# A change to a kernel

A Trainium2 kernel in Tile for eight cores. Each change is traced through the code before it is run; then its result is given, and at the end why.

## The inputs

From the reference program:

~~~python
kernel_name = 'mk_hybrid_d1_jaxref_r8_5054dd'
~~~

The reference program's inputs, by name, type and shape, before any split over the cores:

~~~text
L0_attn_a_x: bfloat16 [16, 256, 128]
L0_attn_a_Wq: bfloat16 [128, 128]
L0_attn_a_bq: bfloat16 [128]
L0_attn_a_Wk: bfloat16 [128, 128]
L0_attn_a_bk: bfloat16 [128]
L0_attn_a_Wv: bfloat16 [128, 128]
L0_attn_a_bv: bfloat16 [128]
L0_attn_b_w_tor: bfloat16 [128, 128]
L0_attn_b_b_tor: bfloat16 [128]
L0_attn_b_in_proj_w: bfloat16 [384, 128]
L0_attn_b_in_proj_b: bfloat16 [384]
L0_attn_b_out_w: bfloat16 [128, 128]
L0_attn_b_out_b: bfloat16 [128]
L0_ffn_Wr: bfloat16 [128, 8]
L0_ffn_Wg: bfloat16 [8, 128, 512]
L0_ffn_Wu: bfloat16 [8, 128, 512]
L0_ffn_Wd: bfloat16 [8, 512, 128]
~~~

## The kernel

This version passes the check below.

~~~python
from contextlib import ExitStack
import ml_dtypes
import numpy as np
import concourse.bass as bass
import concourse.tile as tile
from concourse import mybir
F32 = mybir.dt.float32
BF = mybir.dt.bfloat16
HF = mybir.dt.float16
I32 = mybir.dt.int32
A = mybir.AluOpType
ACT = mybir.ActivationFunctionType
X = mybir.AxisListType.X
EPS = 1e-5
SC8 = 1.0 / float(np.sqrt(8.0))
DSC = 1.0 / float(np.sqrt(12.0))
def input_shard_spec():
    return {"L0_attn_a_x": (None, ("core_a", "core_b"), None)}
NA = 128 + 128 + 128
NBC = 512 + 512 + 512 + 512
def _consts():
    a = np.zeros((128, NA), np.float32)
    c = np.zeros((128, NBC), np.float32)
    ring = np.zeros((16, 16), np.float32)
    for i in range(16):
        ring[i, i] += 1.0
        ring[i, (i + 1) % 16] += 1.0
        ring[i, (i - 1) % 16] += 1.0
    seq = np.repeat(np.arange(16), 2)
    pos = np.tile(np.arange(2), 16)
    bias = np.where(pos[:, None] == pos[None, :], ring[seq][:, seq], -30000.0)
    for p in range(128):
        j = (p // 8) % 4
        a[p, 32 * j : 32 * j + 32] = 1.0
        c[p, 1024 + 32 * (p // 8) : 1024 + 32 * (p // 8) + 32] = 1.0
    a[0:32, 128:256] = np.tile(bias.T, (1, 4))
    a[:, 256:384] = np.eye(128)
    for t in range(4):
        for q in range(32):
            for b2 in range(2):
                c[32 * t + q, 1536 + 128 * (q // 8) + 64 * b2 + 16 * t + 8 * b2 + q % 8] = 1.0
    for p in range(128):
        n = p % 32
        if n < 8:
            t, b2 = divmod(n, 2)
            c[p, 128 * t + 64 * b2 : 128 * t + 64 * b2 + 64] = 1.0
    for jh in range(4):
        for i in range(4):
            o = 512 + 128 * jh + 32 * i
            c[0:32, o : o + 32] = np.eye(32)
            c[32 + 4 * jh + i, o : o + 32] = 1.0
    return a.astype(np.float16), c.astype(np.float16)
POOL_E = ()
EP = 3
LAG = 4
def kernel(tc, ins, outs):
    nc = tc.nc
    P = {k[3:]: v for k, v in ins.items()}
    x = P["attn_a_x"]
    out = outs[0]
    v, s, g, pe = nc.vector, nc.scalar, nc.gpsimd, nc.tensor
    with ExitStack() as es:
        cp = es.enter_context(tc.tile_pool(name="const", bufs=1))
        wk = es.enter_context(tc.tile_pool(name="work", bufs=2))
        ps = es.enter_context(tc.tile_pool(name="psum", bufs=1, space=bass.MemoryType.PSUM))
        NB = {"g": 3, "u": 2, "y": 1, "a0": 1, "a1": 1}
        def bank(tag, dt=F32):
            return ps.tile([128, 512 if dt == F32 else 1024], dt, name="b" + tag, tag=tag, bufs=NB[tag])
        def T(shape, dt=HF, name=None, pool=cp, **k):
            return pool.tile(shape, dt, name=name, **k)
        s.preload_act_table_set("natural_log_exp_and_others")
        xk = T([128, 8, 128], BF, name="xk")
        xr = x.rearrange("b p c -> (b p) c").rearrange("(t r) c -> r t c", r=128)
        nc.sync.dma_start(out=xk[:, 0:4], in_=xr[:, 0:4])
        nc.scalar.dma_start(out=xk[:, 4:8], in_=xr[:, 4:8])
        ca_np, cb_np = _consts()
        ca_d = nc.inline_tensor(ca_np, name="ca_in")
        cb_d = nc.inline_tensor(cb_np, name="cb_in")
        ca = T([128, NA], name="ca")
        cbt = T([128, NBC], name="cbt")
        nc.sync.dma_start(out=ca[:], in_=ca_d[:, :])
        mask4, mask16 = ca[:, 0:128], cbt[:, 1024:1536]
        BMT, I, IP = ca[:, 128:256], ca[:, 256:384], cbt[:, 1536:2048]
        SelA, KM = cbt[:, 0:512], cbt[:, 512:1024]
        pid = nc.partition_id(engines=[mybir.EngineType.PE, mybir.EngineType.SP])
        hb = pid % 2
        wq = T([128, 128], BF, name="wq")
        wkk = T([128, 128], BF, name="wkk")
        wv = T([128, 128], BF, name="wv")
        bq = T([128, 1], BF, name="bq")
        bv = T([128, 128], BF, name="bv")
        nc.scalar.dma_start(out=wq[:], in_=P["attn_a_Wq"][:, :])
        nc.scalar.dma_start(out=bq[:], in_=P["attn_a_bq"].rearrange("(a b) -> a b", b=1))
        nc.scalar.dma_start(out=wkk[:], in_=P["attn_a_Wk"][:, :])
        nc.scalar.dma_start(out=wv[:], in_=P["attn_a_Wv"][:, :])
        nc.sync.dma_start(out=cbt[:], in_=cb_d[:, :])
        nc.sync.dma_start(out=bv[:], in_=P["attn_a_bv"].rearrange("(a b) -> a b", a=1).to_broadcast((128, 128)))
        xo = T([128, 4, 128], BF, name="xo")
        for q in range(4):
            nc.sync.dma_start(out=xo[:, q, :], in_=x[:, bass.ds(hb * 32 + 8 * q, 8), :])
        wr = T([128, 8], BF, name="wr")
        nc.sync.dma_start(out=wr[:], in_=P["ffn_Wr"][:, :])
        Wg = T([128, 8, 512], BF, name="Wg")
        Wu = T([128, 8, 512], BF, name="Wu")
        Wd = T([128, 8, 4, 128], BF, name="Wd")
        for e in range(0, 8, 2):
            nc.sync.dma_start(out=Wg[:, e : e + 2, :], in_=P["ffn_Wg"][e : e + 2].rearrange("e c h -> c e h"))
            nc.sync.dma_start(out=Wu[:, e : e + 2, :], in_=P["ffn_Wu"][e : e + 2].rearrange("e c h -> c e h"))
            nc.sync.dma_start(out=Wd[:, e : e + 2], in_=P["ffn_Wd"][e : e + 2].rearrange("e (p i) c -> p e i c", i=4))
        wtor = T([128, 128], BF, name="wtor")
        win = T([128, 3, 128], BF, name="win")
        wout = T([128, 128], BF, name="wout")
        btor = T([128, 1], BF, name="btor")
        bin_ = T([128, 3], BF, name="bin_")
        bout = T([128, 128], BF, name="bout")
        nc.sync.dma_start(out=wtor[:], in_=P["attn_b_w_tor"][:, :])
        nc.sync.dma_start(out=win[:], in_=P["attn_b_in_proj_w"].rearrange("(a p) e -> p a e", p=128))
        nc.sync.dma_start(out=wout[:], in_=P["attn_b_out_w"][:, :])
        nc.sync.dma_start(out=btor[:], in_=P["attn_b_b_tor"].rearrange("(a b) -> a b", b=1))
        nc.sync.dma_start(out=bin_[:], in_=P["attn_b_in_proj_b"].rearrange("(a p) -> p a", p=128))
        nc.sync.dma_start(out=bout[:], in_=P["attn_b_out_b"].rearrange("(a b) -> a b", a=1).to_broadcast((128, 128)))
        MAGIC = float(0x5F3759DF - (1 << 22))
        mhalf = T([128, 1], F32, name="mhalf")
        g.memset(mhalf[:], -0.5)
        epst = T([128, 1], F32, name="epst")
        g.memset(epst[:], EPS)
        def ln_ops(xin, xn, n, nm, act=(), on_act=False):
            st = T([128, n, 6], F32, name="st" + nm)
            mv = T([128, n, 2], F32, name="mv" + nm)
            rs = T([128, n], F32, name="rs" + nm)
            hx = T([128, n], F32, name="hx" + nm)
            y = rs[:]
            stats = [lambda t=t: v.bn_stats(st[:, t, :], xin[:, t, :]) for t in range(n)]
            stats += [lambda t=t: v.bn_aggr(mv[:, t, :], st[:, t, :]) for t in range(n)]
            if on_act:
                root = [
                    lambda: s.activation(hx[:], mv[:, :, 1], ACT.Ln, bias=epst[:]),
                    lambda: s.activation(y, hx[:], ACT.Exp, scale=-0.5),
                ]
            elif n == 1:
                root = [
                    lambda: g.tensor_scalar(hx[:], mv[:, :, 1], EPS, None, A.add),
                    lambda: g.tensor_tensor(y, hx[:], mhalf[:], A.pow),
                ]
            norm = []
            if act:
                nb = T([128, n], F32, name="nb" + nm)
                root.append(lambda: v.scalar_tensor_tensor(nb[:], mv[:, :, 0], -1.0, y, A.mult, A.mult))
            for t in range(n):
                if t in act:
                    norm.append(lambda t=t: s.activation(xn[:, t, :], xin[:, t, :], ACT.Identity, bias=nb[:, t : t + 1], scale=rs[:, t : t + 1]))
                else:
                    norm.append(lambda t=t: v.tensor_scalar(xn[:, t, :], xin[:, t, :], mv[:, t, 0:1], rs[:, t : t + 1], A.subtract, A.mult))
            return stats, root, norm
        def emit(ops):
            for op in ops:
                op()
        def layernorm(xin, xn, n, nm, act=()):
            for ops in ln_ops(xin, xn, n, nm, act):
                emit(ops)
        xn = T([128, 8, 128], name="xna")
        xnT = T([128, 16, 64], name="xnTa")
        xnTf = xnT[:].rearrange("p b q -> p (b q)")
        kT = T([128, 16, 64], name="kTa")
        vz = T([128, 8, 2, 16, 9], name="vza")
        mA = [T([128, 4, 32], name="mA%d" % h) for h in range(2)]
        for h in range(2):
            g.memset(mA[h][:], 0.0)
        g.memset(vz[:].rearrange("p a b c d -> p (a b c d)"), 0.0)
        for b2 in range(2):
            g.memset(vz[64 * b2 : 64 * b2 + 64, :, b2, :, 8:9], 1.0)
        ENG = mybir.EngineType
        ms = ExitStack()
        ms.enter_context(tc.manual_schedule(engines={ENG.PE, ENG.Activation, ENG.DVE}))
        L = [ln_ops(xk[:, 4 * h : 4 * h + 4], xn[:, 4 * h : 4 * h + 4], 4, "k%d" % h, act=((1, 3), (3,))[h], on_act=True) for h in range(2)]
        def transposes(h):
            pt = bank("a%d" % h, HF)
            for t in range(4):
                pe.transpose(pt[:, 128 * t : 128 * t + 128], xn[:, 4 * h + t, :], I)
            return pt
        bqf = T([128, 1], F32, name="bqf")
        g.tensor_scalar(bqf[:], bq[:], SC8, None, A.mult)
        qT = T([128, 16, 32], name="qTa")
        Qa = T([128, 16, 4, 32], name="Qa")
        def xnt(h, pt):
            s.copy(xnTf[:, 512 * h : 512 * h + 256], pt[:, 0:256])
            v.tensor_copy(xnTf[:, 512 * h + 256 : 512 * h + 512], pt[:, 256:512])
        def keys(h):
            pk = bank("gu"[h])
            pe.matmul(pk[:], lhsT=wkk[:], rhs=xnTf[:, 512 * h : 512 * h + 512], start=True, stop=True)
            return pk
        def keysl(h, pk):
            s.copy(kT[:].rearrange("p b q -> p (b q)")[:, 512 * h : 512 * h + 512], pk[:])
        def queries(h):
            pq = bank("u")
            B = slice(8 * h, 8 * h + 8)
            pe.matmul(pq[:, 0:256].rearrange("p (b q) -> p b q", b=8), lhsT=wq[:], rhs=xnT[:, B, bass.ds(hb * 32, 32)], start=True, stop=True)
            s.activation(qT[:, B].rearrange("p a c -> p (a c)"), pq[:, 0:256], ACT.Identity, bias=bqf[:], scale=SC8)
        def masked(h):
            B = slice(8 * h, 8 * h + 8)
            v.tensor_tensor(Qa[:, B], qT[:, B].rearrange("p b (a q) -> p b a q", a=1).broadcast_to((128, 8, 4, 32)),
                            mask4.rearrange("p (a j q) -> p a j q", a=1, j=4).broadcast_to((128, 8, 4, 32)), A.mult)
        def values(h):
            pv = bank(("y", "a1")[h])
            for t in range(4):
                pe.matmul(pv[:, 128 * t : 128 * t + 128], lhsT=xnTf[:, 128 * (4 * h + t) : 128 * (4 * h + t) + 128], rhs=wv[:], start=True, stop=True)
            for b2 in range(2):
                s.copy(vz[64 * b2 : 64 * b2 + 64, 4 * h : 4 * h + 4, b2, :, 0:8],
                       pv[64 * b2 : 64 * b2 + 64, :].rearrange("p (t h d) -> p t h d", t=4, d=8))
        emit(L[0][0])
        emit(L[0][1][:2])
        emit(L[1][0][:3])
        emit(L[0][1][2:])
        emit(L[0][2])
        emit(L[1][0][3:])
        emit(L[1][1][:2])
        pt0 = transposes(0)
        xnt(0, pt0)
        emit(L[1][1][2:])
        pk0 = keys(0)
        queries(0)
        emit(L[1][2])
        keysl(0, pk0)
        pt1 = transposes(1)
        masked(0)
        xnt(1, pt1)
        pk1 = keys(1)
        queries(1)
        keysl(1, pk1)
        TG = (("a0", "g", "g", "g"), ("u", "u", "y", "a1"))
        AT = [T([128, 4, 4, 4, 32], name="ATa%d" % h) for h in range(2)]
        oa = [T([128, 2, 128], name="oa%d" % h) for h in range(2)]
        def rows(r):
            return slice(32 * r, 32 * r + 32)
        def scores(h):
            S = [bank(TG[h][r]) for r in range(4)]
            for b, r in [(b, r) for rr in ((0, 1), (2, 3)) for b in range(8) for r in rr]:
                if True:
                    pe.matmul(S[r][:, 64 * b : 64 * b + 64], lhsT=Qa[rows(r), 8 * h + b].rearrange("p j q -> p (j q)"),
                              rhs=kT[rows(r), 8 * h + b, :], start=True, stop=True, tile_position=(32 * r, 0))
            return S
        def maxima(h, S):
            for r in range(4):
                v.tensor_reduce(mA[h][:, r, 0:8], S[r][:].rearrange("p (b k) -> p b k", k=64), X, A.max, negate=True)
        mTs = [T([128, 128], name="mTa%d" % h) for h in range(2)]
        def probs_max(h):
            pt = bank(TG[h][0], HF)
            pe.transpose(pt[:, 0:128], mA[h][:].rearrange("p a b -> p (a b)"), I)
            s.copy(mTs[h][:], pt[:, 0:128])
        def probs(h):
            mT = mTs[h]
            S2 = [bank(TG[h][r]) for r in (1, 2, 3, 0)]
            for t in range(4):
                for r in range(4):
                    pe.matmul(S2[r][:, 128 * t : 128 * t + 128], lhsT=SelA[rows(r), 128 * t : 128 * t + 128], rhs=mT[rows(r), :],
                              start=(t == 0), stop=False, tile_position=(32 * r, 0), skip_group_check=True)
            for t in range(4):
                for b2 in range(2):
                    for r in range(4):
                        b = 8 * h + 2 * t + b2
                        pe.matmul(S2[r][64 * b2 : 64 * b2 + 64, 128 * t : 128 * t + 128], lhsT=kT[rows(r), b, :],
                                  rhs=Qa[rows(r), b].rearrange("p j q -> p (j q)"),
                                  start=False, stop=True, tile_position=(32 * r, 64 * b2), skip_group_check=True)
            for r in range(4):
                s.activation(AT[h][:, r].rearrange("p t j q -> p (t j q)"), S2[r][:], ACT.Exp)
        def mix(h):
            O = bank(TG[h][1])
            Ov = O[:, 0:288].rearrange("p (b h d) -> p b h d", b=2, d=9)
            for hh in range(16):
                for t in range(4):
                    pe.matmul(Ov[32 * t : 32 * t + 32, :, hh, :], lhsT=AT[h][:, hh // 4, t, hh % 4, :], rhs=vz[:, 4 * h + t, :, hh, :],
                              start=True, stop=True, tile_position=(0, 32 * t))
            rc = T([128, 2, 16, 1], F32, name="rc%d" % h)
            v.reciprocal(rc[:], Ov[:, :, :, 8:9])
            v.tensor_tensor(oa[h][:].rearrange("p b (h d) -> p b h d", d=8), Ov[:, :, :, 0:8], rc[:].broadcast_to((128, 2, 16, 8)), A.mult)
        xbv = T([128, 4, 128], F32, name="xbv")
        g.tensor_tensor(xbv[:], xo[:], bv[:].rearrange("p (a c) -> p a c", a=1).broadcast_to((128, 4, 128)), A.add)
        S0 = scores(0)
        masked(1)
        values(0)
        values(1)
        maxima(0, S0)
        S1 = scores(1)
        maxima(1, S1)
        probs_max(0)
        probs(0)
        probs_max(1)
        probs(1)
        mix(0)
        mix(1)
        px = bank("a0")
        for qt in range(4):
            for h in range(2):
                for b2 in range(2):
                    pe.matmul(px[64 * h : 64 * h + 64, 128 * qt : 128 * qt + 128], lhsT=IP[:, 128 * qt + 64 * b2 : 128 * qt + 64 * b2 + 64],
                              rhs=oa[h][:, b2, :], start=(b2 == 0 and qt == 0), stop=(b2 == 1), tile_position=(0, 64 * h), skip_group_check=True)
        x1 = [T([128, 1, 128], F32, name="x1%d" % q) for q in range(4)]
        def resid(q):
            v.tensor_tensor(x1[q][:, 0, :], px[:, 128 * q : 128 * q + 128], xbv[:, q, :], A.add)
        resid(0)
        wT = T([128, 3, 128], BF, name="wT")
        woT = T([128, 128], BF, name="woT")
        WB = T([128, 3, 128], name="WB")
        bB = T([128, 1], F32, name="bB")
        bvB = T([128, 1], BF, name="bvB")
        boB = T([128, 128], F32, name="boB")
        bBs = T([128, 1], F32, name="bBs")
        xTz = [T([128, 4, 160], name="xTz%d" % i) for i in range(2)]
        vzb = [T([128, 4, 16, 9], name="vzb%d" % i) for i in range(2)]
        mB = [T([128, 128], name="mB%d" % i) for i in range(2)]
        MT = [T([128, 128], name="MT%d" % i) for i in range(2)]
        nbank = [0]
        def abank(dt=F32):
            nbank[0] ^= 1
            return bank("a%d" % nbank[0], dt)
        def prep_memsets():
            for i in range(2):
                g.memset(xTz[i][:].rearrange("p a b -> p (a b)"), 0.0)
                g.memset(vzb[i][:].rearrange("p a b c -> p (a b c)"), 0.0)
                for k in range(4):
                    g.memset(vzb[i][32 * k : 32 * k + 32, k, :, 8:9], 1.0)
                g.memset(mB[i][:], 0.0)
                g.tensor_copy(MT[i][:], BMT)
            g.tensor_copy(Ib[:], I)
        Ib = T([128, 128], BF, name="Ib")
        def prep_b():
            st = {}
            def s0():
                pt = st["pt"] = abank(BF)
                for i in range(3):
                    pe.transpose(pt[:, 128 * i : 128 * i + 128], win[:, i, :], Ib[:])
                pe.transpose(pt[:, 384:512], wout[:], Ib[:])
            def s0l():
                s.copy(wT[:].rearrange("p a b -> p (a b)"), st["pt"][:, 0:384])
                s.copy(woT[:], st["pt"][:, 384:512])
            def s1():
                pc = st["pc"] = abank()
                pe.matmul(pc[:, 0:384], lhsT=wtor[:], rhs=wT[:].rearrange("p a b -> p (a b)"), start=True, stop=True)
                for i in range(2):
                    pe.matmul(pc[:, 384 + i : 385 + i], lhsT=wT[:, 2 * i, :], rhs=btor[:], start=True, stop=True, skip_group_check=True)
            def s1l():
                pc = st["pc"]
                s.copy(WB[:].rearrange("p a b -> p (a b)"), pc[:, 0:384])
                v.tensor_tensor(bB[:], pc[:, 384:385], bin_[:, 0:1], A.add)
                v.tensor_tensor(bvB[:], pc[:, 385:386], bin_[:, 2:3], A.add)
                v.tensor_scalar(bBs[:], bB[:], SC8, None, A.mult)
            def s2():
                po = st["po"] = abank()
                pe.matmul(po[:, 0:128], lhsT=bvB[:].broadcast_to((128, 128)), rhs=woT[:], start=True, stop=True)
            def s2l():
                v.tensor_tensor(boB[:], st["po"][:, 0:128], bout[:], A.add)
            return [(s0, s0l), (s1, s1l), (s2, s2l)]
        R = {}
        def route(nm, xin, skip=0):
            st = {}
            xn = T([128, 1, 128], name="xnf" + nm)
            stats, root, norm = ln_ops(xin, xn, 1, nm, on_act=nm == "f0")
            xT = T([128, 128], name="xT" + nm)
            top = T([128, 8], F32, name="top" + nm)
            d = T([128, 1], F32, name="d" + nm)
            th = T([128, 1], F32, name="th" + nm)
            g2 = T([128, 8], F32, name="g2" + nm)
            g1 = T([128, 8], F32, name="g1" + nm)
            cb = T([128, 8], F32, name="cb" + nm)
            cbh = T([128, 8], name="cbh" + nm)
            xc = T([128, 8, 128], name="xc" + nm)
            cbs = T([128, 8, 128], name="cbs" + nm)
            R[nm] = (xT, xc, cb)
            def tr():
                st["pt"] = abank(HF)
                pe.transpose(st["pt"][:, 0:128], xn[:, 0, :], I)
            def trl():
                v.tensor_copy(xT[:], st["pt"][:, 0:128])
            def lg():
                st["pl"] = abank()
                pe.matmul(st["pl"][:, 0:8], lhsT=xT[:], rhs=wr[:], start=True, stop=True)
            def lgl():
                l = st["pl"][:, 0:8]
                v.max(top[:], l)
                v.tensor_tensor(d[:], top[:, 0:1], top[:, 1:2], A.subtract)
                v.tensor_scalar(g2[:], l, top[:, 1:2], 0.5 * DSC, A.is_ge, A.mult)
                v.tensor_scalar(g1[:], l, top[:, 0:1], DSC, A.is_ge, A.mult)
            def tn():
                s.activation(th[:], d[:], ACT.Tanh, scale=0.5)
                v.tensor_tensor(g1[:], g1[:], g2[:], A.subtract)
            def tnl():
                v.scalar_tensor_tensor(cb[:], g1[:], th[:], g2[:], A.mult, A.add)
                v.tensor_copy(cbh[:], cb[:])
            def bc(e0, e1):
                def f():
                    pcb = st["pcb"] = abank()
                    for e in range(e0, e1):
                        pe.matmul(pcb[:, 128 * (e - e0) : 128 * (e - e0) + 128], lhsT=cbh[:, e : e + 1].broadcast_to((128, 128)), rhs=I, start=True, stop=True)
                def l():
                    s.copy(cbs[:, e0:e1, :].rearrange("p a b -> p (a b)"), st["pcb"][:, 0 : 128 * (e1 - e0)])
                return f, l
            def wx(e0, e1):
                def f():
                    for e in range(e0, e1, 2):
                        n = min(2, e1 - e)
                        g.tensor_tensor(xc[:, e : e + n, :], cbs[:, e : e + n, :], xT[:].rearrange("p (a c) -> p a c", a=1).broadcast_to((128, n, 128)), A.mult)
                return f
            def nop():
                pass
            m = min(skip + 4, 8)
            b1, b2 = bc(skip, m), bc(m, 8)
            return [
                (lambda: emit(stats), lambda: emit(root)),
                (nop, lambda: emit(norm)),
                (tr, trl),
                (lg, lgl),
                (tn, tnl),
                b1,
                (wx(skip, m), nop),
                (nop, nop),
                b2,
                (wx(m, 8), nop),
            ]
        order = ["f0", "f1", "f2", "f3", "g0", "g1", "g2", "g3"]
        xin, xout = {}, {}
        for q in range(4):
            xin["f%d" % q] = x1[q]
            x2q = T([128, 1, 128], F32, name="x2%d" % q)
            x3q = T([128, 1, 128], F32, name="x3%d" % q)
            xout["f%d" % q] = x2q[:, 0, :]
            xin["g%d" % q] = x3q
        x2 = [xout["f%d" % q] for q in range(4)]
        x4a = T([128, 3, 128], BF, name="x4a")
        x4b = T([128, 1, 128], BF, name="x4b")
        for q in range(4):
            xout["g%d" % q] = x4a[:, q, :] if q < 3 else x4b[:, 0, :]
        pg, pu, sgs, hhs, uss, ys = {}, {}, {}, {}, {}, {}
        def pool_mult(K):
            return K < 56 and K % 8 in POOL_E
        def gate(K):
            nm, e = order[K // 8], K % 8
            pg[K] = bank("g")
            for c in range(4):
                pe.matmul(pg[K][:, 128 * c : 128 * c + 128], lhsT=Wg[:, e, c::4], rhs=R[nm][0][:], start=True, stop=True)
        def up(K):
            nm, e = order[K // 8], K % 8
            pu[K] = bank("u")
            rhs = R[nm][0][:] if K < EP else R[nm][1][:, e, :]
            for c in range(4):
                pe.matmul(pu[K][:, 128 * c : 128 * c + 128], lhsT=Wu[:, e, c::4], rhs=rhs, start=True, stop=True)
        def silu(K):
            sgs[K] = T([128, 512], BF, name="sg", pool=wk, bufs=4)
            s.activation(sgs[K][:], pg.pop(K)[:], ACT.Silu)
        def ucopy(K):
            if pool_mult(K):
                uss[K] = T([128, 512], BF, name="us", pool=wk, bufs=3)
                s.copy(uss[K][:], pu.pop(K)[:])
        def mult(K):
            hhs[K] = T([128, 4, 128], BF, name="hh", pool=wk, bufs=7)
            hf = hhs[K][:].rearrange("p a b -> p (a b)")
            if pool_mult(K):
                g.tensor_tensor(hf, sgs.pop(K)[:], uss.pop(K)[:], A.mult)
            else:
                v.tensor_tensor(hf, sgs.pop(K)[:], pu.pop(K)[:], A.mult)
        def down(K):
            b, e = K // 8, K % 8
            if e == 0:
                ys[b] = bank("y")
            h = hhs.pop(K)
            o = 128 * (e + 1) if K < EP else 0
            for c in range(4):
                pe.matmul(ys[b][:, o : o + 128], lhsT=h[:, c, :], rhs=Wd[:, e, c, :], start=(e == 0 and c == 0),
                          stop=(c == 3 and (K < EP or e == 7)), skip_group_check=True)
        def fin(b):
            nm = order[b]
            y = ys.pop(b)
            base = xin[nm][:, 0, :]
            if b == 0:
                acc = T([128, 128], F32, name="acc")
                for k in range(EP):
                    v.scalar_tensor_tensor(acc[:], y[:, 128 * (k + 1) : 128 * (k + 2)], R[nm][2][:, k : k + 1], acc[:] if k else base, A.mult, A.add)
                base = acc[:]
            v.tensor_tensor(xout[nm], y[:, 0:128], base, A.add)
        def attn_b(q):
            nm = "b%d" % q
            st = {}
            x2q = x2[q]
            xn = T([128, 1, 128], name="xnb" + nm)
            stats, root, norm = ln_ops(x2q.rearrange("p (a c) -> p a c", a=1), xn, 1, nm)
            xz, vb, m, mt = xTz[q % 2], vzb[q % 2], mB[q % 2], MT[q % 2]
            xd = xz[:, :, 0:32]
            xzf = xz[:].rearrange("p a b -> p (a b)")
            x2b = T([128, 128], F32, name="x2b" + nm)
            qTb = T([128, 4, 32], name="qTb" + nm)
            kTb = T([128, 4, 32], name="kTb" + nm)
            Q = T([128, 4, 16, 32], name="Qb" + nm)
            ATb = T([128, 16, 32], name="ATb" + nm)
            rc = T([128, 16, 1], F32, name="rcb" + nm)
            on = T([128, 128], name="on" + nm)
            oT = T([128, 16, 4, 2], name="oT" + nm)
            def tr():
                st["pt"] = abank(HF)
                pe.transpose(st["pt"][:, 0:128], xn[:, 0, :], I)
                g.tensor_tensor(x2b[:], x2q, boB[:], A.add)
            def trl():
                s.copy(xd.rearrange("p a (b w) -> p a b w", w=2), st["pt"][:, 0:128].rearrange("p (b a w) -> p a b w", b=16, w=2))
            def qk():
                pk = st["pk"] = abank()
                pkv = pk[:, 0:256].rearrange("p (w a k) -> p w a k", w=2, a=4)
                pe.matmul(pkv[:, 0], lhsT=WB[:, 0, :], rhs=xd, start=True, stop=True)
                pe.matmul(pkv[:, 1], lhsT=WB[:, 1, :], rhs=xd, start=True, stop=True)
            def qkl():
                s.activation(qTb[:].rearrange("p a b -> p (a b)"), st["pk"][:, 0:128], ACT.Identity, scale=SC8, bias=bBs[:])
                s.copy(kTb[:].rearrange("p a b -> p (a b)"), st["pk"][:, 128:256])
            def vals():
                for a in range(0, 4, 2):
                    v.tensor_tensor(Q[:, a : a + 2],
                                    qTb[:, a : a + 2].rearrange("p a (h q) -> p a h q", h=1).broadcast_to((128, 2, 16, 32)),
                                    mask16.rearrange("p (a h q) -> p a h q", a=1, h=16).broadcast_to((128, 2, 16, 32)), A.mult)
                pv = st["pv"] = abank()
                for i in range(4):
                    pe.matmul(pv[:, 128 * i : 128 * i + 128], lhsT=xzf[:, 128 * i : 128 * i + 128], rhs=WB[:, 2, :], start=True, stop=True)
            def valsl():
                s.copy(vb[:, :, :, 0:8], st["pv"][:].rearrange("p (i h d) -> p i h d", i=4, d=8))
            def sc():
                S = st["S"] = abank()
                Sv = S[:].rearrange("p (g a k) -> p g a k", g=4, a=4)
                pe.matmul(S[:].rearrange("p (g k) -> p g k", k=32), lhsT=BMT,
                          rhs=I[:, 0:32].rearrange("p (a k) -> p a k", a=1).broadcast_to((128, 16, 32)), start=True, stop=False, skip_group_check=True)
                for a in range(4):
                    for j in range(4):
                        pe.matmul(Sv[:, j, a, :], lhsT=Q[:, a, 4 * j : 4 * j + 4, :].rearrange("p j q -> p (j q)"), rhs=kTb[:, a, :],
                                  start=False, stop=True, skip_group_check=True)
            def scl():
                v.tensor_reduce(m[:, 32:48], st["S"][:].rearrange("p (b k) -> p b k", k=32), X, A.max, negate=True)
            def mx():
                st["pt"] = abank(HF)
                pe.transpose(st["pt"][:, 0:128], m[:], I)
            def mxl():
                v.tensor_copy(mt[32:48, :], st["pt"][32:48, 0:128])
            def s2():
                S2 = st["S2"] = abank()
                for j in range(4):
                    pe.matmul(S2[:, 128 * j : 128 * j + 128], lhsT=KM[:, 128 * j : 128 * j + 128], rhs=mt[:], start=(j == 0), stop=False, skip_group_check=True)
                for i in range(4):
                    pe.matmul(S2[32 * i : 32 * i + 32, :], lhsT=kTb[:, i, :], rhs=Q[:, i].rearrange("p h q -> p (h q)"),
                              start=False, stop=True, tile_position=(0, 32 * i), skip_group_check=True)
            def s2l():
                s.activation(ATb[:].rearrange("p h q -> p (h q)"), st["S2"][:], ACT.Exp)
            def av():
                O = st["O"] = abank()
                for hh in range(16):
                    for i in range(4):
                        pe.matmul(O[32 * i : 32 * i + 32, 9 * hh : 9 * hh + 9], lhsT=ATb[:, hh, :], rhs=vb[:, i, hh, :],
                                  start=True, stop=True, tile_position=(0, 32 * i))
            def nrm():
                Ov = st["O"][:, 0:144].rearrange("p (h d) -> p h d", d=9)
                v.reciprocal(rc[:], Ov[:, :, 8:9])
                v.tensor_tensor(on[:].rearrange("p (h d) -> p h d", d=8), Ov[:, :, 0:8], rc[:].broadcast_to((128, 16, 8)), A.mult)
            def to():
                st["pt"] = abank(HF)
                pe.transpose(st["pt"][:, 0:128], on[:], I)
            def tol():
                s.copy(oT[:], st["pt"][:, 0:128].rearrange("p (a b w) -> p b a w", a=4, w=2))
            def op():
                st["py"] = abank()
                pe.matmul(st["py"][:, 0:128], lhsT=oT[:].rearrange("p b a w -> p (b a w)"), rhs=woT[:], start=True, stop=True)
            def opl():
                v.tensor_tensor(xin["g%d" % q][:, 0, :], st["py"][:, 0:128], x2b[:], A.add)
            def nop():
                pass
            return [
                (lambda: emit(stats), lambda: emit(root)),
                (nop, lambda: emit(norm)),
                (tr, trl),
                (qk, qkl),
                (vals, valsl),
                (sc, scl),
                (mx, mxl),
                (s2, s2l),
                (nop, av),
                (nrm, nop),
                (to, tol),
                (op, opl),
            ]
        dp = es.enter_context(tc.tile_pool(name="dram", bufs=1, space=bass.MemoryType.DRAM))
        ov = out.rearrange("b (R a q) c -> a R b (q c)", R=8, a=4)
        def send(q0, n, x4):
            every = dp.tile([8, n, 128, 128], BF, name="every%d" % q0)
            with tc.collective(replica_groups=[list(range(8))], shared_outs=[every[:]], sems=1) as cc:
                (recv,) = cc.sems
                cc.remote_dma_broadcast_einops(every[:], x4[:], remote_sem=recv, repeat="R p n f -> S R n p f")
                cc.wait_inc(recv, 16, acquire=[every[:]])
            for k in range(n):
                nc.sync.dma_start(out=ov[q0 + k], in_=every[:, k].rearrange("R (b q) c -> R b (q c)", b=16))
        plan = {}
        def at(step, stages):
            for i, stg in enumerate(stages):
                plan.setdefault(step + i, []).append(stg)
        r = route("f0", x1[0], EP)
        for i, (early, late) in enumerate(r[:4]):
            early()
            late()
            if i < 3:
                resid(i + 1)
        ms.close()
        ms.enter_context(tc.manual_schedule(engines={ENG.PE, ENG.Activation, ENG.DVE, ENG.Pool}))
        at(-1, r[4:])
        at(0, route("f1", x1[1]))
        at(4, route("f2", x1[2]))
        at(8, route("f3", x1[3]))
        at(10, prep_b())
        for q in range(4):
            at(8 * q + 8 + LAG, attn_b(q) + route("g%d" % q, xin["g%d" % q]))
        prep_memsets()
        for K in range(-1, 64 + LAG + 1):
            if K - LAG >= 8 and (K - LAG) % 8 == 0:
                fin((K - LAG) // 8 - 1)
                if K - LAG == 56:
                    send(0, 3, x4a)
            stages = plan.get(K, [])
            if K + 1 < 64:
                gate(K + 1)
            if 0 <= K < 64:
                silu(K)
                up(K)
            if 0 <= K - 1 < 64:
                ucopy(K - 1)
                mult(K - 1)
            for early, _ in stages:
                early()
            if 0 <= K - LAG < 64:
                down(K - LAG)
            for _, late in stages:
                late()
        ms.close()
        send(3, 1, x4b)
~~~

## The check

Each version is built for the chip and then run in the instruction-level simulator with its race detector on. The run must end, and the outputs must be finite and agree with the reference within bounds. A version can fail by a data race, a semaphore race, a deadlock, NaN or inf, wrong values, a read of memory that it has not written, or a refusal by the build. The simulator fills memory that was never written with NaN and refuses most reads of bytes that still belong to an earlier tile. Tile gives a tile its slot at its first write; tiles of one tag take their slots in the order in which the code first writes them, while other ready work may be reordered; a deadlock over slots is found when the kernel is built.

## Change 1, to the kernel above

~~~diff
--- before.py
+++ after.py
@@ -172,7 +172,7 @@
         ENG = mybir.EngineType
         ms = ExitStack()
         ms.enter_context(tc.manual_schedule(engines={ENG.PE, ENG.Activation, ENG.DVE}))
-        L = [ln_ops(xk[:, 4 * h : 4 * h + 4], xn[:, 4 * h : 4 * h + 4], 4, "k%d" % h, act=((1, 3), (3,))[h], on_act=True) for h in range(2)]
+        L = [ln_ops(xk[:, 4 * h : 4 * h + 4], xn[:, 4 * h : 4 * h + 4], 4, "k%d" % h, act=((1, 3), ())[h], on_act=True) for h in range(2)]
         def transposes(h):
             pt = bank("a%d" % h, HF)
             for t in range(4):
@@ -183,14 +183,13 @@
         qT = T([128, 16, 32], name="qTa")
         Qa = T([128, 16, 4, 32], name="Qa")
         def xnt(h, pt):
-            s.copy(xnTf[:, 512 * h : 512 * h + 256], pt[:, 0:256])
-            v.tensor_copy(xnTf[:, 512 * h + 256 : 512 * h + 512], pt[:, 256:512])
+            s.copy(xnTf[:, 512 * h : 512 * h + 512], pt[:, 0:512])
         def keys(h):
             pk = bank("gu"[h])
             pe.matmul(pk[:], lhsT=wkk[:], rhs=xnTf[:, 512 * h : 512 * h + 512], start=True, stop=True)
             return pk
         def keysl(h, pk):
-            s.copy(kT[:].rearrange("p b q -> p (b q)")[:, 512 * h : 512 * h + 512], pk[:])
+            (v.tensor_copy, s.copy)[h](kT[:].rearrange("p b q -> p (b q)")[:, 512 * h : 512 * h + 512], pk[:])
         def queries(h):
             pq = bank("u")
             B = slice(8 * h, 8 * h + 8)
@@ -217,16 +216,13 @@
         pt0 = transposes(0)
         xnt(0, pt0)
         emit(L[1][1][2:])
+        emit(L[1][2])
         pk0 = keys(0)
         queries(0)
-        emit(L[1][2])
         keysl(0, pk0)
         pt1 = transposes(1)
         masked(0)
         xnt(1, pt1)
-        pk1 = keys(1)
-        queries(1)
-        keysl(1, pk1)
         TG = (("a0", "g", "g", "g"), ("u", "u", "y", "a1"))
         AT = [T([128, 4, 4, 4, 32], name="ATa%d" % h) for h in range(2)]
         oa = [T([128, 2, 128], name="oa%d" % h) for h in range(2)]
@@ -239,14 +235,14 @@
                     pe.matmul(S[r][:, 64 * b : 64 * b + 64], lhsT=Qa[rows(r), 8 * h + b].rearrange("p j q -> p (j q)"),
                               rhs=kT[rows(r), 8 * h + b, :], start=True, stop=True, tile_position=(32 * r, 0))
             return S
-        def maxima(h, S):
-            for r in range(4):
+        def maxima(h, S, rr=range(4)):
+            for r in rr:
                 v.tensor_reduce(mA[h][:, r, 0:8], S[r][:].rearrange("p (b k) -> p b k", k=64), X, A.max, negate=True)
         mTs = [T([128, 128], name="mTa%d" % h) for h in range(2)]
         def probs_max(h):
             pt = bank(TG[h][0], HF)
             pe.transpose(pt[:, 0:128], mA[h][:].rearrange("p a b -> p (a b)"), I)
-            s.copy(mTs[h][:], pt[:, 0:128])
+            (s.copy, v.tensor_copy)[h](mTs[h][:], pt[:, 0:128])
         def probs(h):
             mT = mTs[h]
             S2 = [bank(TG[h][r]) for r in (1, 2, 3, 0)]
@@ -276,10 +272,14 @@
         xbv = T([128, 4, 128], F32, name="xbv")
         g.tensor_tensor(xbv[:], xo[:], bv[:].rearrange("p (a c) -> p a c", a=1).broadcast_to((128, 4, 128)), A.add)
         S0 = scores(0)
+        maxima(0, S0, (0, 1))
+        pk1 = keys(1)
+        queries(1)
+        keysl(1, pk1)
         masked(1)
+        maxima(0, S0, (2, 3))
         values(0)
         values(1)
-        maxima(0, S0)
         S1 = scores(1)
         maxima(1, S1)
         probs_max(0)
@@ -288,15 +288,15 @@
         probs(1)
         mix(0)
         mix(1)
-        px = bank("a0")
-        for qt in range(4):
-            for h in range(2):
+        px = [bank("a0"), bank("a1")]
+        for h in range(2):
+            for qt in range(4):
                 for b2 in range(2):
-                    pe.matmul(px[64 * h : 64 * h + 64, 128 * qt : 128 * qt + 128], lhsT=IP[:, 128 * qt + 64 * b2 : 128 * qt + 64 * b2 + 64],
-                              rhs=oa[h][:, b2, :], start=(b2 == 0 and qt == 0), stop=(b2 == 1), tile_position=(0, 64 * h), skip_group_check=True)
+                    pe.matmul(px[qt > 0][64 * h : 64 * h + 64, 128 * qt : 128 * qt + 128], lhsT=IP[:, 128 * qt + 64 * b2 : 128 * qt + 64 * b2 + 64],
+                              rhs=oa[h][:, b2, :], start=(b2 == 0 and qt < 2), stop=(b2 == 1), tile_position=(0, 64 * h), skip_group_check=True)
         x1 = [T([128, 1, 128], F32, name="x1%d" % q) for q in range(4)]
         def resid(q):
-            v.tensor_tensor(x1[q][:, 0, :], px[:, 128 * q : 128 * q + 128], xbv[:, q, :], A.add)
+            v.tensor_tensor(x1[q][:, 0, :], px[q > 0][:, 128 * q : 128 * q + 128], xbv[:, q, :], A.add)
         resid(0)
         wT = T([128, 3, 128], BF, name="wT")
         woT = T([128, 128], BF, name="woT")
@@ -596,6 +596,8 @@
         for i, (early, late) in enumerate(r[:4]):
             early()
             late()
+            if i == 0:
+                s.preload_act_table_set("silu_and_others")
             if i < 3:
                 resid(i + 1)
         ms.close()
~~~

### Trace

1. Diff, in order.
   - `act=((1, 3), ())[h]`: the second half's normalisation moves wholly to DVE; `nbk1` disappears.
   - `xnt`: one ScalarE copy of columns 0:512 of the "a0"/"a1" transpose bank replaces a ScalarE/DVE pair.
   - `keysl`: half 0 goes to DVE, reading tag "g" and writing `kT`.
   - `emit(L[1][2])` moves before `keys(0)`. `keys(1)`, `queries(1)`, `keysl(1, pk1)` move behind `scores(0)`; tag "u".
   - `maxima` takes a list of row tiles; `maxima(0, ...)` is split.
   - `probs_max`: half 1's copy moves to DVE.
   - `px` becomes two tiles, tags "a0" and "a1"; h becomes the outer loop; `start` changes; `resid` picks `px[q > 0]`.
   - A table preload of `silu_and_others` is added after stage 0 of route f0.

2. Empty `act`. Does `L[1][1][2:]` still need an operation? With `if act:` false the root list is exactly Ln and Exp, both emitted by `emit(L[1][1][:2])`, so the slice is empty. All four norms take the `else` branch with `mv` and `rs`, which are written earlier. No `nb` is referenced. Closed.

3. `xnt`. `pt[:, 0:512]` is fp16 in a 1024-column fp16 bank, and four transposes of 128 columns fill 0..511. Every byte read is written, and the output is SBUF. ScalarE may read PSUM at any dtype. Closed.

4. `keysl(0)`. `v.tensor_copy` reads fp32 PSUM and writes fp16 SBUF over columns 0..511, that is `kT[:, 0:8]`. DVE order is norms of half 1, this copy, `masked(0)`. The copy needs only PE's `keys(0)`, whose operand comes from `xnt(0)` on ScalarE. No loop appears.

5. Does `scores(0)` read anything moved behind it? It reads `Qa` and `kT` at b = 0..7 only, written by `masked(0)` and `keysl(0)`. Slots: "a0" frees after `xnt(0)`. Tag "g" has 3 slots, one held by pk0 until `keysl(0)`; S0[1], S0[2], S0[3] take the other two and then pk0's. All of those readers stand earlier in code order. Closed.

6. Tag "u", 2 slots: pq0, then pk1, then pq1. pq1 needs pq0's slot, freed by the activation in `queries(0)`, which is earlier on ScalarE. S1[0], S1[1] need pk1 and pq1 free: the activation of `queries(1)` and `keysl(1)`, both earlier than `scores(1)`. S1[2] on "y" and S1[3] on "a1" wait for the copies in `values(0)` and `values(1)`, also earlier. `masked(1)` on DVE waits for `queries(1)`, which needs no later DVE work. Closed.

7. Split `maxima`. Calls (0, 1) and (2, 3) cover r = 0..3, so all of `mA[0][:, r, 0:8]` is written before `probs_max(0)`; half 1 uses the default range. `probs_max(1)` on DVE follows `maxima(1)`, which produces its transpose's operand, and S2[3] on "u" waits for it without anything later on DVE. Closed.

8. `px` flags. For h=0, qt=0, b2=0 starts in "a0", clearing that bank on partitions 0..63; b2=1 adds. qt=1, b2=0 starts in "a1"; b2=1 adds. qt=2, b2=0 has no start, but its columns 256..383 have clear bits, so it overwrites, and b2=1 adds; qt=3 likewise on 384..511. h=1 uses partitions 64..127, other quadrants. The Trainium skill's PSUM page says a first matmul clears the whole bank only over the quadrants written, and that later groups on disjoint columns overwrite where bits are clear. The values are right.

9. Lifetime of `px[1]`. Tag "a1" has `NB["a1"] = 1`. The reads are `resid(1)`, `resid(2)`, `resid(3)`, each a DVE `v.tensor_tensor` on `px[1]`. Who next writes a tile of tag "a1"? `abank` does `nbank[0] ^= 1` starting from 0, so its first call yields "a1". Stage closures call it only when run, and the first run is route f0's.
   The loop over `r[:4]`:
   - i=0: stats, root; preload; `resid(1)`.
   - i=1: norm; `resid(2)`.
   - i=2: `tr` does `st["pt"] = abank(HF)`, tag "a1", and PE transposes into it; `trl` does `v.tensor_copy(xT[:], ...)`; only then `resid(3)`.
   - i=3: `lg` takes "a0".

10. Can the transpose at i=2 obtain the slot? `px[1]` is released after all its accessors, `resid(3)` included. `manual_schedule` names PE, Activation and DVE and is still open (`ms.close()` follows the loop), so DVE keeps code order: `trl` before `resid(3)`. The transpose waits for `resid(3)`; `resid(3)` stands behind `trl`; `trl` reads what the transpose writes. That is a cycle.

11. Did the earlier form have it? There `px` sat wholly on "a0". The first `abank` took "a1", last used by half 1's S2, already read by Exp. `lg` took "a0" only at i=3, after `resid(3)` at i=2. The new placement of columns 128..511 on "a1" creates the cycle; `px[0]` on "a0" is free after `resid(0)`.

12. Preload. It follows Ln and Exp of f0's root on ScalarE. Whether Tanh in `tn` lies in the new set decides only the number of table loads, since the Trainium skill's ScalarE page says the back end places a load before each activation needing one. It is not a wrong-value fault on the printed lines.

13. Weighing. The arithmetic, the flags and the other slot moves close. The "a1" cycle at i=2 does not depend on timing: one slot, one in-order DVE queue, and a last read placed after the dependent copy. The forecast is a deadlock over slots, found at build.

Verdict before the run: it deadlocks (chance of passing: 4 in 100).

### Result

The version deadlocked.

~~~text
concourse.bass_interp.DeadlockException: Deadlock detected!
Tile ba1_674 (needed by I-675, InstMatmult from kernel.py::371) is waiting for a slot of tag 'a1' of pool 'psum' (bufs=1); all of that tag's slots are held by ba1_601.
If the tiles on a line above must be live at the same time, raise bufs= for their tag or give some of them another tag.
Core 0, ins I-676, InstTensorCopy from kernel.py::373 deadlocked waiting for instruction I-675, InstMatmult from kernel.py::371 to complete in instruction I-676
Core 0, ins I-677, InstTensorTensor from kernel.py::299 deadlocked waiting for instruction I-676, InstTensorCopy from kernel.py::373 to start in instruction I-677
Core 0, ins I-679, InstMatmult from kernel.py::376 deadlocked waiting for instruction I-676, InstTensorCopy from kernel.py::373 to complete in instruction I-679
Core 0, ins I-679, InstMatmult from kernel.py::376 deadlocked waiting for instruction I-675, InstMatmult from kernel.py::371 to start in instruction I-679
Core 0, ins I-680, InstMax from kernel.py::379 deadlocked waiting for instruction I-679, InstMatmult from kernel.py::376 to complete in instruction I-680
Core 0, ins I-680, InstMax from kernel.py::379 deadlocked waiting for instruction I-677, InstTensorTensor from kernel.py::299 to start in instruction I-680
Core 0, ins I-681, InstTensorTensor from kernel.py::380 deadlocked waiting for instruction I-680, InstMax from kernel.py::379 to complete in instruction I-681
Core 0, ins I-682, InstTensorScalarPtr from kernel.py::381 deadlocked waiting for instruction I-680, InstMax from kernel.py::379 to complete in instruction I-682
Core 0, ins I-682, InstTensorScalarPtr from kernel.py::381 deadlocked waiting for instruction I-681, InstTensorTensor from kernel.py::380 to start in instruction I-682
Core 0, ins I-683, InstTensorScalarPtr from kernel.py::382 deadlocked waiting for instruction I-680, InstMax fr
~~~

## Trying a fix

Steps 9 and 10 found this: `ba1_601` is `px[1]`, I-675 is the transpose in `tr`, I-676 `trl`, I-677 `resid(3)`. The repair can end the last read of the tile on "a1" before `trl`; swapping the two tags does so and keeps both the split and the `resid` interleaving.

~~~diff
--- before.py
+++ after.py
@@ -289,5 +289,5 @@
         mix(0)
         mix(1)
-        px = [bank("a0"), bank("a1")]
+        px = [bank("a1"), bank("a0")]
         for h in range(2):
             for qt in range(4):
~~~

`tr` now takes "a1" from `px[0]`, whose only reader `resid(0)` comes before the loop. `lg` takes "a0" from `px[1]`, and `resid(3)` precedes `lgl` on DVE, so neither wait closes a loop. Before `px`, both banks are released by Exp reads that need no later work. Start flags and columns go with the tiles, so they stay right. What remains is a fault that the deadlock hid in the moved stages or the table preload; none is visible. Chance of passing: 90 in 100.

The patched version passed the check.

The pass confirms that swapping the tags opens the cycle, and that no second fault shows in the moved stages or the preload as combined; no hunk was tested alone, and the patched version was not run on a chip. The patch cures the fault and keeps the two tiles and the `resid` interleaving. `lg` still waits for `resid(3)`, as before change 1. Emitting `resid(3)` before `tr` is another place to mend.

## Why change 1 failed

The deciding rule comes from the code and the message: a one-slot tag cannot pass to its next tile while the last reader of the old tile is ordered behind a consumer of the new one. Before change 1 all of `px` was on "a0", which `abank` next asks for in `lg` at i=3, after `resid(3)`.

On a chip. The build stops while the instructions are being ordered, so no program exists and nothing reaches a chip.

The trace in hindsight. Steps 9 and 10 decided it, and they hold: the first `abank` call yields "a1", and `resid(3)` sits behind `trl` on DVE. Step 11 names correctly what protected the older kernel. The patched version differs from the failing one only in the swapped tags of `px[0]` and `px[1]`, so its pass settles, for the simulator, the doubts closed in steps 2 to 8 and 12: the moved `keys(1)` and `queries(1)`, the split `maxima`, the `start` flags and the preload.

To carry over. When a tile is moved to another tag under a manual schedule, find the tile that next takes its slot and check that no reader of the old tile stands, on its in-order engine, behind work that depends on the new one, directly or through other engines. Where tags alternate through a helper such as `abank`, count its calls from the start.
